# A change to a kernel

A Trainium2 kernel in Tile for eight cores. Each change is traced through the code before it is run; then its result is given, and at the end why.

## The inputs

From the reference program:

~~~python
kernel_name = 'mk_perceiver_d1_seqx_r4_9c2898'
~~~

The reference program's inputs, by name, type and shape, before any split over the cores:

~~~text
x: bfloat16 [16, 64, 1024]
ctx_4096: bfloat16 [16, 1024, 1024]
L0_xattn_x1_scale: bfloat16 [1]
L0_xattn_x1_zp: bfloat16 [1]
L0_xattn_x2_scale: bfloat16 [1]
L0_xattn_x2_zp: bfloat16 [1]
L0_attn_Wqkv: bfloat16 [1024, 1088]
L0_attn_Wo: bfloat16 [1024, 1024]
L0_ffn_weight: bfloat16 [1024, 1024]
L0_ffn_bias: bfloat16 [1024]
L0_ffn_gate_w: bfloat16 [8, 1024]
L0_ffn_in_channel_scale: bfloat16 [8, 1024]
L0_ffn_out_channel_scale: bfloat16 [8, 1024]
~~~

## The kernel

This version passes the check below.

~~~python
import numpy as np
import ml_dtypes
import concourse.tile as tile
from concourse import mybir
from concourse.libnrt import PhysicalAddress, get_dma_mask_from_physical, logical_to_physical_core_id
F32 = mybir.dt.float32
BF = mybir.dt.bfloat16
HF = mybir.dt.float16
ALU = mybir.AluOpType
ACT = mybir.ActivationFunctionType
AX = mybir.AxisListType
ENG = mybir.EngineType
NEG = -1e30
EPS = 1e-5
MAGIC = 1024.0
def input_shard_spec():
    ax = ("core_a", "core_b", "hbm")
    return {"x": (ax, None, None), "ctx_4096": (ax, None, None), "L0_ffn_weight": (ax, None)}
def _consts():
    bf = ml_dtypes.bfloat16
    r = np.arange(64)
    mB = np.where(r[None, :] > r[:, None], NEG, 0.0)
    slopes = 2.0 ** (-0.25 * (np.arange(32) + 1.0))
    def pad(m):
        o = np.zeros((128, m.shape[1]))
        o[:m.shape[0]] = m
        return o
    dd = np.concatenate([np.eye(64), np.eye(64)], axis=1)
    bl = np.concatenate([dd, np.ones((3, 128))])
    tl = np.concatenate([dd, np.tile(np.tile(r, 2)[None, :], (3, 1))])
    bones = np.kron(np.eye(2), np.ones((64, 64)))
    main = np.concatenate([np.eye(128), pad(mB), pad(mB.T), pad(bl), pad(tl), bones, dd.T], axis=1).astype(bf)
    def split3(v):
        v = v.astype(np.float64)
        hi = v.astype(bf)
        r1 = v - hi.astype(np.float64)
        lo = r1.astype(bf)
        return np.stack([hi, lo, (r1 - lo.astype(np.float64)).astype(bf)])
    order = [hb * 4 + j for j in range(4) for hb in range(8)]
    sB = split3((slopes[order][:, None] * r[None, :]).reshape(-1))
    sT = split3(np.repeat(slopes[order], 64))
    rows = np.concatenate([sB, sT], axis=1).astype(bf)
    return main, rows
def kernel(tc, ins, outs):
    nc = tc.nc
    V, S, G, T = nc.vector, nc.scalar, nc.gpsimd, nc.tensor
    out = outs[0]
    x_d, ctx_d = ins["x"], ins["ctx_4096"]
    wqkv_d, wo_d = ins["L0_attn_Wqkv"], ins["L0_attn_Wo"]
    w_d, bias_d, gw_d = ins["L0_ffn_weight"], ins["L0_ffn_bias"], ins["L0_ffn_gate_w"]
    ics_d, ocs_d = ins["L0_ffn_in_channel_scale"], ins["L0_ffn_out_channel_scale"]
    main_np, rows_np = _consts()
    main_d = nc.inline_tensor(main_np, name="k_main")
    rows_d = nc.inline_tensor(rows_np, name="k_rows")
    with tc.tile_pool(name="sb", bufs=1) as sb, \
         tc.tile_pool(name="ps", bufs=1, space=tile.bass.MemoryType.PSUM) as ps:
        def bank(i, shape, dt=F32):
            return ps.tile(shape, dt, tag=f"bank{i}", name=f"bank{i}")
        def st(shape, dt, name):
            return sb.tile(shape, dt, name=name)
        S.preload_act_table_set("natural_log_exp_and_others")
        def load(q, o, i):
            return q.dma_start(out=o, in_=i)
        x_sb = st([128, 1024], BF, "x_sb")
        sc = st([128, 4], BF, "sc")
        main = st([128, 704], BF, "main")
        wsh = st([128, 1024], BF, "wsh")
        wqkv = st([128, 8, 1088], BF, "wqkv")
        wo = st([128, 8, 1024], BF, "wo")
        bias = st([128, 1024], BF, "bias")
        NCH, CW = 4, 256
        ctx = [st([128, 2, 8, CW], BF, f"ctx{c}") for c in range(NCH)]
        snames = ["L0_xattn_x1_scale", "L0_xattn_x1_zp", "L0_xattn_x2_scale", "L0_xattn_x2_zp"]
        pieces = [(c, k0, b) for c in range(NCH) for k0 in (0, 4) for b in range(2)]
        def load_piece(c, k0, b):
            load(nc.sync, ctx[c][:, b, k0:k0 + 4],
                 ctx_d[b, k0 * 128:(k0 + 4) * 128, c * CW:(c + 1) * CW].rearrange("(kt p) n -> p kt n", p=128))
        load(nc.sync, x_sb[:], x_d[:, :, :].rearrange("b s d -> (b s) d"))
        load(nc.gpsimd, sc[:, 1:2], ins[snames[1]][:].partition_broadcast(128))
        for i in (2, 3, 0):
            load(nc.scalar, sc[:, i:i + 1], ins[snames[i]][:].partition_broadcast(128))
        for p in pieces:
            load_piece(*p)
        cB = st([67, 32, 64], BF, "cB")
        cT = st([67, 32, 64], BF, "cT")
        gw = st([8, 1024], BF, "gw")
        ics = st([8, 1024], BF, "ics")
        ocs = st([8, 1024], BF, "ocs")
        load(nc.sync, main[:, 128:704], main_d[:, 128:704])
        load(nc.sync, gw[:], gw_d[:, :])
        load(nc.sync, cB[64:67].rearrange("p a b -> p (a b)"), rows_d[:, 0:2048])
        load(nc.sync, wsh[:], w_d[:, :])
        for k0, n in ((0, 2), (2, 2), (4, 2), (6, 1), (7, 1)):
            load(nc.sync, wqkv[:, k0:k0 + n], wqkv_d[k0 * 128:(k0 + n) * 128, :].rearrange("(kt p) n -> p kt n", p=128))
        load(nc.sync, cT[64:67].rearrange("p a b -> p (a b)"), rows_d[:, 2048:4096])
        load(nc.sync, ics[:], ics_d[:, :])
        load(nc.sync, ocs[:], ocs_d[:, :])
        wo_v = wo_d[:, :].rearrange("(g blk d) n -> g d blk n", g=4, blk=8)
        for g in range(4):
            load(nc.sync, wo[g * 32:(g + 1) * 32], wo_v[g])
        load(nc.sync, bias[:], bias_d[:].partition_broadcast(128))
        load(nc.gpsimd, main[:, 0:128], main_d[:, 0:128])
        ident = main[:, 0:128]
        blh = main[0:67, 256:384]
        tlh = main[0:67, 384:512]
        bones = main[:, 512:640]
        dd = main[:, 640:704]
        epst = st([128, 1], F32, "epst")
        vs = st([128, 2, 2, 32], BF, "vs")
        scf = st([128, 4], F32, "scf")
        s1, z1, s2, z2 = (scf[:, i:i + 1] for i in range(4))
        der = st([128, 8], F32, "der")
        inv1, inv2, zm1, zm2, s12, nsz = (der[:, i:i + 1] for i in range(6))
        bn1 = st([128, 2, 6], F32, "bn1")
        bn2 = st([128, 4, 6], F32, "bn2")
        mv1 = st([128, 2], F32, "mv1")
        mv2 = st([128, 2], F32, "mv2")
        lr1 = st([128, 2], F32, "lr1")
        lr2 = st([128, 2], F32, "lr2")
        ab = st([128, 2], F32, "ab")
        qa = st([128, 1024], HF, "qa")
        q1c = st([128, 1024], HF, "q1c")
        rs = st([128, 2], F32, "rs")
        identh = st([128, 128], HF, "identh")
        q1T = st([128, 8, 128], HF, "q1T")
        xb = st([128, 1024], F32, "xb")
        x1 = st([128, 1024], F32, "x1")
        gwT = st([128, 8, 10], BF, "gwT")
        gm = st([8, 1], F32, "gm")
        onesm = st([128, 128], BF, "onesm")
        wmine = st([128, 1024], BF, "wmine")
        wT = st([128, 1024], BF, "wT")
        wall = st([128, 8, 1024], BF, "wall")
        every = st([128, 8, 1024], BF, "every")
        mine = st([128, 1024], BF, "mine")
        xn = st([128, 1024], BF, "xn2")
        xT = st([128, 8, 128], BF, "xT2")
        dvar = st([128, 128], F32, "dvar")
        r2b = st([128, 128], F32, "r2b")
        ones32 = st([128, 128], F32, "ones32")
        wk4 = st([128, 8, 4, 32], BF, "wk4")
        qT = st([128, 8, 128], BF, "qT")
        kT = st([128, 128], BF, "kT")
        nm = st([128, 32], F32, "nm")
        dg = st([128, 4, 8, 64], BF, "dg")
        PT = st([128, 4, 8, 64], BF, "PT")
        rd = st([128, 4, 256], F32, "rd")
        aT = st([128, 8, 128], BF, "aT")
        onesb = st([128, 1], BF, "onesb")
        def rstd(lr, var, **kw):
            S.activation(lr[:, 0:1], var, ACT.Ln, bias=epst[:], **kw)
            S.activation(lr[:, 1:2], lr[:, 0:1], ACT.Exp, scale=-0.5)
            return lr[:, 1:2]
        def qscale(i, eng, lo=0, hi=4):
            c, k0, b = pieces[i]
            raw = ctx[c][:, b, k0 + lo:k0 + hi]
            if eng is not S:
                eng.tensor_scalar(raw.bitcast(HF), raw, inv2, zm2, ALU.mult, ALU.add)
            else:
                S.activation(raw.bitcast(HF), raw, ACT.Identity, bias=zm2, scale=inv2)
        def qclip(i, eng, lo=0, hi=4):
            c, k0, b = pieces[i]
            qf = ctx[c][:, b, k0 + lo:k0 + hi].bitcast(HF)
            eng.tensor_scalar(qf, qf, MAGIC, MAGIC + 255.0, ALU.max, ALU.min)
        def filler(n, o):
            for _ in range(n):
                T.matmul(o, lhsT=ident, rhs=x_sb[:, 0:256], start=True, stop=True, skip_group_check=True)
        def s1_mm(c, k0):
            for kt in range(k0, k0 + 4):
                for b in range(2):
                    T.matmul(acc[c][b * 64:(b + 1) * 64], lhsT=q1T[:, kt, b * 64:(b + 1) * 64], rhs=ctx[c][:, b, kt].bitcast(HF),
                             start=kt == 0, stop=kt == 7)
        def evac1(c):
            sl = slice(c * CW, (c + 1) * CW)
            V.scalar_tensor_tensor(x1[:, sl], acc[c][:], s12, xb[:, sl], ALU.mult, ALU.add)
        def stats1(c):
            V.bn_stats(bn2[:, c], x1[:, c * CW:(c + 1) * CW])
        with tc.manual_schedule(engines={ENG.PE, ENG.Activation, ENG.DVE}), \
             tc.collective(replica_groups=[list(range(8))], shared_outs=[wall[:], every[:]], sems=5) as cc:
            with tc.manual_schedule(engines={ENG.Pool}):
                V.memset(epst[:], EPS)
                G.memset(onesb[:], 1.0 / 1024.0)
                G.memset(onesm[:], 1.0 / 1024.0)
                G.memset(gwT[:, :, 8:9], 1.0 / 1024.0)
                G.memset(gwT[:, :, 9:10], -1.0 / 1024.0)
                G.memset(ones32[:], 1.0)
                V.memset(vs[:], 0.0)
                V.memset(vs[0:64, 0, 1], 1.0)
                V.memset(vs[64:128, 1, 1], 1.0)
                for i in range(2):
                    V.bn_stats(bn1[:, i], x_sb[:, i * 512:(i + 1) * 512])
                V.bn_aggr(mv1[:], bn1[:])
                m1, r1 = mv1[:, 0:1], rstd(lr1, mv1[:, 1:2])
                V.tensor_copy(scf[:, 2:4], sc[:, 2:4])
                V.reciprocal(inv2, s2)
                V.tensor_scalar(zm2, z2, MAGIC, None, ALU.add)
                qscale(0, V)
                qscale(1, S)
                V.tensor_copy(scf[:, 0:2], sc[:, 0:2])
                V.reciprocal(inv1, s1)
                V.tensor_scalar(zm1, z1, MAGIC, None, ALU.add)
                qclip(0, V)
                V.tensor_tensor(ab[:, 0:1], r1, inv1, ALU.mult)
                V.tensor_tensor(s12, s1, s2, ALU.mult)
                V.scalar_tensor_tensor(ab[:, 1:2], ab[:, 0:1], m1, zm1, ALU.mult, ALU.subtract)
                V.scalar_tensor_tensor(nsz, s12, -1.0, zm2, ALU.mult, ALU.mult)
                V.tensor_scalar(qa[:], x_sb[:], ab[:, 0:1], ab[:, 1:2], ALU.mult, ALU.subtract)
                qscale(2, S)
                qscale(3, G)
                V.tensor_copy(identh[:], ident)
                V.tensor_scalar(qa[:], qa[:], MAGIC, MAGIC + 255.0, ALU.max, ALU.min)
                qclip(1, V)
                V.tensor_scalar(q1c[:], qa[:], zm1, None, ALU.subtract)
                fb = bank(7, [128, 256])
                for _ in range(21):
                    T.matmul(fb[:, 0:128], lhsT=ident, rhs=ident, start=True, stop=True, skip_group_check=True)
                qt = bank(4, [128, 8, 128], HF)
                for kt in range(8):
                    T.transpose(qt[:, kt], q1c[:, kt * 128:(kt + 1) * 128], identh[:])
                filler(4, fb[:])
                qscale(4, V)
                qclip(2, V)
                qscale(5, S)
                qscale(6, S)
                qclip(4, V)
                V.tensor_copy(q1T[:, 0:4], qt[:, 0:4])
                V.tensor_copy(q1T[:, 4:8], qt[:, 4:8])
                ones = st([128, 1], HF, "ones")
                G.memset(ones[:], 1.0)
                onef = st([128, 1], F32, "onef")
                G.memset(onef[:], 1.0)
                rsp = bank(5, [128, 1])
                acc = [bank(c, [128, CW]) for c in range(NCH)]
                qclip(3, V)
                qscale(7, G)
                s1_mm(0, 0)
                for kt in range(8):
                    T.matmul(rsp[:], lhsT=q1T[:, kt], rhs=ones[:], start=kt == 0, stop=kt == 7)
                filler(2, fb[:])
                qclip(5, V)
                qclip(6, V)
                qclip(7, V)
                V.tensor_tensor(rs[:, 1:2], rsp[:], nsz, ALU.mult)
                for c in range(4):
                    sl = slice(c * 256, c * 256 + 256)
                    G.tensor_scalar(xb[:, sl], x_sb[:, sl], onef[:], rs[:, 1:2], ALU.mult, ALU.add)
                s1_mm(0, 4)
                filler(1, fb[:])
                qscale(8, S)
                qscale(9, S)
                qclip(8, V)
                s1_mm(1, 0)
                filler(1, fb[:])
                qscale(10, S)
                evac1(0)
                qclip(9, V)
                qscale(11, V)
                stats1(0)
                s1_mm(1, 4)
                filler(2, fb[:])
                qscale(12, S)
                qscale(13, G)
                evac1(1)
                qclip(10, V)
                s1_mm(2, 0)
                filler(1, fb[:])
                qclip(11, V)
                s1_mm(2, 4)
                filler(3, fb[:])
                qscale(14, S)
                gwc = st([8, 1024], BF, "gwc")
                S.activation(gwc[:], gw[:], ACT.Identity, scale=-1.0 / 1024.0, accum_out=gm[:])
                S.activation(gwc[:], gw[:], ACT.Identity, bias=gm[:])
                qclip(12, V)
                qclip(13, V)
                s1_mm(3, 0)
                qscale(15, V)
                qclip(14, V)
                qclip(15, V, 0, 2)
                qclip(15, V, 2, 4)
                evac1(2)
                stats1(1)
                s1_mm(3, 4)
                evac1(3)
                stats1(2)
                stats1(3)
                tpw = bank(7, [128, 8, 128], BF)
                for ht in range(8):
                    T.transpose(tpw[:, ht], wsh[:, ht * 128:(ht + 1) * 128], ident)
                S.copy(wT[:], tpw[:].rearrange("p a b -> p (a b)"))
                G.tensor_copy(cB[0:64], main[0:64, 128:192].unsqueeze(1).to_broadcast([64, 32, 64]))
                G.tensor_copy(cT[0:64], main[0:64, 192:256].unsqueeze(1).to_broadcast([64, 32, 64]))
            sB = []
            def sB_const(j):
                s = bank(4 + j, [128, 8, 64])
                T.matmul(s[:], lhsT=blh, rhs=cB[:, j * 8:(j + 1) * 8], start=True, stop=False, skip_group_check=True)
                sB.append(s)
            for j in range(3):
                sB_const(j)
            tpg = bank(3, [128, 8, 8], BF)
            for kt in range(8):
                T.transpose(tpg[:, kt], gwc[:, kt * 128:(kt + 1) * 128], ident[0:8, 0:8])
            S.copy(gwT[:, :, 0:8], tpg[:])
            sB_const(3)
            V.bn_aggr(mv2[:], bn2[:])
            m2 = mv2[:, 0:1]
            V.tensor_scalar(xn[:, 0:512], x1[:, 0:512], m2, None, ALU.subtract)
            V.tensor_scalar(xn[:, 512:1024], x1[:, 512:1024], m2, None, ALU.subtract)
            V.tensor_scalar(dvar[:], ident, mv2[:, 1:2], None, ALU.mult)
            r2 = rstd(lr2, mv2[:, 1:2])
            tpa = [bank(0, [128, 4, 128], BF), bank(2, [128, 4, 128], BF)]
            varb = bank(1, [128, 128])
            def x_T(kt):
                T.transpose(tpa[kt // 4][:, kt % 4], xn[:, kt * 128:(kt + 1) * 128], ident)
            for kt in range(8):
                x_T(kt)
            V.tensor_copy(xT[:, 0:4], tpa[0][:])
            V.tensor_copy(xT[:, 4:8], tpa[1][:])
            T.matmul(varb[:], lhsT=ones32[:], rhs=dvar[:], start=True, stop=True)
            S.activation(r2b[:], varb[:], ACT.Ln, bias=epst[:])
            S.activation(r2b[:], r2b[:], ACT.Exp, scale=-0.5)
            kv = bank(1, [128, 512])
            for k0, n in ((0, 2), (2, 2), (4, 2), (6, 1), (7, 1)):
                G.tensor_copy(wk4[:, k0:k0 + n], wqkv[:, k0:k0 + n, 1024:1056].unsqueeze(2).to_broadcast([128, n, 4, 32]))
            qpb = [bank(2, [128, 1, 128]), bank(0, [128, 3, 128]), bank(3, [128, 4, 128])]
            qp = [(qpb[0], 0)] + [(qpb[1], i) for i in range(3)] + [(qpb[2], i) for i in range(4)]
            def kv_mm(kt):
                T.matmul(kv[:, 0:128], lhsT=wk4[:, kt].rearrange("p a b -> p (a b)"), rhs=xT[:, kt], start=kt == 0, stop=kt == 7, skip_group_check=True)
                T.matmul(kv[:, 128:160], lhsT=xT[:, kt], rhs=wqkv[:, kt, 1056:1088], start=False, stop=kt == 7, skip_group_check=True)
            def q_mm(ms, kt):
                for m in ms:
                    T.matmul(qp[m][0][:, qp[m][1]], lhsT=wqkv[:, kt, m * 128:(m + 1) * 128], rhs=xT[:, kt],
                             start=kt == 0 and qp[m][1] == 0, stop=kt == 7, skip_group_check=True)
            for kt in range(8):
                q_mm((4, 5, 6, 7), kt)
                if kt >= 2:
                    kv_mm(kt - 2)
                if kt == 3:
                    q_mm((0, 1, 2, 3), 0)
                if kt == 5:
                    q_mm((0, 1, 2, 3), 1)
                    q_mm((0, 1, 2, 3), 2)
                    q_mm((0, 1, 2, 3), 3)
            kv_mm(6)
            kv_mm(7)
            for ms in ((1, 2, 3), (0,)):
                for kt in range(4, 8):
                    q_mm(ms, kt)
            V.scalar_tensor_tensor(kT[:], kv[:, 0:128], 32.0 ** -0.5, r2b[:], ALU.mult, ALU.mult)
            for b in range(2):
                bp = slice(b * 64, (b + 1) * 64)
                S.activation(vs[bp, b, 0], kv[bp, 128:160], ACT.Copy, scale=r2[bp])
            S.activation(wmine[:], wT[:], ACT.Sign)
            for i, (h0, n) in ((2, (4, 4)), (1, (1, 3)), (0, (0, 1))):
                V.tensor_tensor(qT[:, h0:h0 + n], qpb[i][:], r2b[:].unsqueeze(1).to_broadcast([128, n, 128]), ALU.mult)
            sT = [bank(j, [128, 8, 64]) for j in range(4)]
            def sT_const(j):
                T.matmul(sT[j][:], lhsT=tlh, rhs=cT[:, j * 8:(j + 1) * 8], start=True, stop=False, skip_group_check=True)
            for hb in (4, 5, 6, 7, 1, 2, 3, 0):
                for j in range(4):
                    for b in range(2):
                        jp, bq = slice(32 * j, 32 * j + 32), slice(64 * b, 64 * b + 64)
                        T.matmul(sB[j][bq, hb], lhsT=qT[jp, hb, bq], rhs=kT[jp, bq], start=False, stop=hb == 0,
                                 skip_group_check=True, tile_position=(32 * j, 64 * b))
            for j in range(4):
                sT_const(j)
            def sT_qk(j):
                for b in range(2):
                    jp, bq = slice(32 * j, 32 * j + 32), slice(64 * b, 64 * b + 64)
                    T.matmul(sT[j][bq], lhsT=kT[jp, bq], rhs=qT[jp, :, bq], start=False, stop=False,
                             skip_group_check=True, tile_position=(32 * j, 64 * b))
            pv = [None] * 4
            def vmax(j):
                V.tensor_reduce(nm[:, j * 8:(j + 1) * 8], sB[j][:], AX.X, ALU.max, negate=True)
            def diag(j, eng, h0, n):
                if eng is S:
                    for h in range(h0, h0 + n):
                        S.activation(dg[:, j, h], dd, ACT.Copy, scale=nm[:, j * 8 + h:j * 8 + h + 1])
                    return
                eng.tensor_tensor(dg[:, j, h0:h0 + n], dd.unsqueeze(1).to_broadcast([128, n, 64]),
                                  nm[:, j * 8 + h0:j * 8 + h0 + n].unsqueeze(2).to_broadcast([128, n, 64]), ALU.mult)
            def sub_max(j):
                T.matmul(sT[j][:], lhsT=bones, rhs=dg[:, j], start=False, stop=True, skip_group_check=True)
            def exp(j):
                S.activation(PT[:, j], sT[j][:], ACT.Exp)
            def PV(j):
                if j == 0:
                    pv[j] = (pv4[:, 0:256], bank(5, [128, 256])[:])
                else:
                    t = bank((None, 6, 7, 5)[j], [128, 512])
                    pv[j] = (t[:, 0:256], t[:, 256:512])
                for i in range(2):
                    for h in range(2):
                        for b in range(2):
                            o = h * 128 + b * 64
                            for g in range(4):
                                T.matmul(pv[j][i][g * 32:(g + 1) * 32, o:o + 64], lhsT=vs[:, b, 1 - i], rhs=PT[:, j, 2 * g + h],
                                         start=True, stop=True, skip_group_check=True, tile_position=(0, 32 * g))
            def norm(j, parts=1):
                n = 256 // parts
                sls = [slice(i * n, i * n + n) for i in range(parts)]
                for sl in sls:
                    S.activation(rd[:, j, sl], pv[j][0][:, sl], ACT.Ln)
                for sl in sls:
                    S.activation(rd[:, j, sl], rd[:, j, sl], ACT.Exp, scale=-1.0)
                for i, sl in enumerate(sls):
                    o = aT[:, j:j + 5:4] if parts == 1 else aT[:, j + 4 * i:j + 4 * i + 1]
                    V.tensor_tensor(o, pv[j][1][:, sl].rearrange("p (a b) -> p a b", b=128),
                                    rd[:, j, sl].rearrange("p (a b) -> p a b", b=128), ALU.mult)
            def Wo(c, j, ii=(0, 1), hh=(0, 4)):
                for i in ii:
                    for blk in [j + h for h in hh]:
                        T.matmul(op_of[c, i], lhsT=wo[:, blk, (2 * c + i) * 128:(2 * c + i + 1) * 128], rhs=aT[:, blk],
                                 start=blk == 0 and (i == 0 or c == 3), stop=blk == 7 and c < 3, skip_group_check=True)
            def x1_T(c, ii=(0, 1)):
                for i in ii:
                    T.matmul(op_of[c, i], lhsT=xn[:, (2 * c + i) * 128:(2 * c + i + 1) * 128], rhs=ident,
                             start=False, stop=True, skip_group_check=True)
            vmax(0)
            diag(0, G, 0, 5)
            diag(0, S, 5, 3)
            for j in range(4):
                sT_qk(j)
            vmax(1)
            diag(1, G, 2, 4)
            diag(1, S, 6, 2)
            inc = cc.remote_dma_broadcast_einops(
                wall[:], wmine[:],
                remote_sem=cc.sems[0], repeat="R p f -> S p R f")
            cc.wait_inc(cc.sems[0], inc, acquire=[wall[:]])
            vmax(2)
            diag(1, V, 0, 2)
            vmax(3)
            diag(2, G, 4, 4)
            diag(2, V, 0, 4)
            diag(3, G, 3, 5)
            diag(3, V, 0, 3)
            pv4 = bank(4, [128, 512])
            def pf(n):
                for _ in range(n):
                    T.matmul(pv4[:, 264:512], lhsT=ident, rhs=main[:, 0:248], start=True, stop=True, skip_group_check=True)
            pf(1)
            sub_max(0)
            exp(0)
            pf(2)
            sub_max(1)
            exp(1)
            pf(1)
            PV(0)
            sub_max(2)
            norm(0, 2)
            exp(2)
            PV(1)
            sub_max(3)
            exp(3)
            norm(1)
            opb = [bank((4, 1, 2, 3)[c], [128, 2, 128]) for c in range(4)]
            op7 = bank(0, [128, 128])
            op_of = {(c, i): opb[c][:, i] for c in range(4) for i in range(2)}
            op_of[3, 1] = op7[:]
            Wo(0, 0, hh=(0,))
            Wo(1, 0, hh=(0,))
            Wo(0, 0, hh=(4,))
            Wo(1, 0, hh=(4,))
            PV(2)
            norm(2)
            Wo(2, 0)
            Wo(3, 0)
            PV(3)
            norm(3)
            for c in range(4):
                Wo(c, 1)
            Wo(0, 2)
            Wo(1, 2)
            x3T = st([128, 8, 128], BF, "x3T")
            sqT = st([128, 8, 128], BF, "sqT")
            Wo(0, 3)
            Wo(1, 3)
            Wo(2, 2)
            Wo(2, 3)
            for i in range(2):
                Wo(3, 2, (i,))
                Wo(3, 3, (i,))
                x1_T(3, (i,))
            lg = bank(6, [128, 10])
            ss = bank(7, [128, 1])
            def logit(c):
                for kt in (2 * c, 2 * c + 1):
                    T.matmul(lg[:], lhsT=x3T[:, kt], rhs=gwT[:, kt], start=kt == 0, stop=kt == 7)
            def sumsq(c):
                for kt in (2 * c, 2 * c + 1):
                    T.matmul(ss[:], lhsT=sqT[:, kt], rhs=onesb[:, 0:1], start=kt == 0, stop=kt == 7)
            def evac(eng, k2, src):
                (S.copy if eng is S else V.tensor_copy)(x3T[:, k2], src)
            def square(eng, k2):
                eng.tensor_tensor(sqT[:, k2], x3T[:, k2], x3T[:, k2], ALU.mult)
            def evac_add(c):
                k2 = slice(2 * c, 2 * c + 2)
                V.tensor_tensor(x3T[:, k2], opb[c][:], xT[:, k2], ALU.add)
            evac_add(0)
            square(G, slice(0, 2))
            evac_add(1)
            S.activation(sqT[:, 2:4], x3T[:, 2:4], ACT.Square)
            evac_add(2)
            evac(S, 6, op_of[3, 0])
            square(V, slice(4, 6))
            square(V, 6)
            evac(S, 7, op_of[3, 1])
            S.activation(sqT[:, 7], op_of[3, 1], ACT.Square)
            mb = bank(1, [128, 128])
            def mean(c):
                for kt in (2 * c, 2 * c + 1):
                    T.matmul(mb[:], lhsT=onesm[:], rhs=x3T[:, kt], start=kt == 0, stop=kt == 7)
            x2t = bank(5, [128, 8, 128], BF)
            ff = bank(2, [128, 256])
            logit(0)
            logit(1)
            sumsq(0)
            sumsq(1)
            mean(0)
            mean(1)
            logit(2)
            sumsq(2)
            logit(3)
            sumsq(3)
            mean(2)
            mean(3)
            for kt in range(8):
                T.transpose(x2t[:, kt], x3T[:, kt], ident)
            r3t = st([128, 2], F32, "r3t")
            nvar, r3 = r3t[:, 0:1], r3t[:, 1:2]
            nmx = st([128, 2], F32, "nmx")
            lgr = st([128, 8], BF, "lgr")
            E_ = st([128, 8], BF, "E_")
            Z = st([128, 4], F32, "Z")
            mbs = st([128, 128], BF, "mbs")
            V.tensor_scalar(nvar, lg[:, 8:9], lg[:, 9:10], EPS, ALU.mult, ALU.add)
            S.activation(r3, ss[:], ACT.Ln, bias=nvar)
            S.activation(r3, r3, ACT.Exp, scale=-0.5)
            V.tensor_reduce(nmx[:, 0:1], lg[:, 0:8], AX.X, ALU.max, negate=True)
            lgs = st([128, 8], F32, "lgs")
            V.tensor_scalar(lgs[:], lg[:, 0:8], nmx[:, 0:1], None, ALU.add)
            S.copy(mbs[:], mb[:])
            V.tensor_scalar(lgr[:], lgs[:], r3, None, ALU.mult)
            x2b = st([128, 1024], BF, "x2b")
            def resid(half):
                sl = slice(half * 512, half * 512 + 512)
                V.scalar_tensor_tensor(x2b[:, sl], x2t[:, half * 4:half * 4 + 4].rearrange("p a b -> p (a b)"), m2, bias[:, sl],
                                       ALU.add, ALU.add)
            x3c = st([128, 8, 128], BF, "x3c")
            for h in range(2):
                V.tensor_tensor(x3c[:, 4 * h:4 * h + 4], x3T[:, 4 * h:4 * h + 4], mbs[:].unsqueeze(1).to_broadcast([128, 4, 128]), ALU.subtract)
            rp = bank(3, [8, 128], BF)
            T.transpose(rp[:], lgr[:], ident)
            filler(2, ff[:])
            ET = st([8, 128], BF, "ET")
            S.activation(ET[:], rp[:], ACT.Exp)
            S.activation(E_[:], lgr[:], ACT.Exp, accum_out=Z[:, 0:1])
            V.reciprocal(Z[:, 1:2], Z[:, 0:1])
            G.tensor_scalar(Z[:, 3:4], r3, Z[:, 1:2], Z[:, 1:2], ALU.mult, ALU.mult)
            xsT = st([128, 8, 128], BF, "xsT")
            isp = [bank(0, [128, 2, 128]), bank(2, [128, 2, 128]), bank(1, [128, 4, 128])]
            for kt in (0, 1, 4, 5, 6, 7, 2, 3):
                o = isp[2][:, kt - 4] if kt >= 4 else isp[kt // 2][:, kt % 2]
                T.matmul(o, lhsT=ics[:, kt * 128:(kt + 1) * 128], rhs=ET[:], start=True, stop=True)
            isb = st([128, 4, 128], BF, "isb")
            S.copy(isb[:, 0:2], isp[2][:, 0:2])
            S.copy(isb[:, 2:4], isp[2][:, 2:4])
            for q in range(4):
                k2 = slice(2 * q, 2 * q + 2)
                V.tensor_tensor(xsT[:, k2], isp[q][:] if q < 2 else isb[:, 2 * q - 4:2 * q - 2], x3c[:, k2], ALU.mult)
            osc = st([128, 1024], F32, "osc")
            def oscale(half):
                sl = slice(half * 512, half * 512 + 512)
                osp = bank(4 if half == 0 else 3, [128, 512])
                T.matmul(osp[:], lhsT=ET[:], rhs=ocs[:, sl], start=True, stop=True)
                S.activation(osc[:, sl], osp[:], ACT.Copy, scale=Z[:, 3:4])
            resid(0)
            oscale(0)
            tmp = st([128, 1024], BF, "tmp")
            for c in range(4):
                sl = slice(c * 256, c * 256 + 256)
                y = bank((6, 7, 0, 1)[c], [128, 2, 128])
                for kt in range(8):
                    T.matmul(y[:], lhsT=xsT[:, kt], rhs=wall[:, 2 * c:2 * c + 2, kt * 128:(kt + 1) * 128], start=kt == 0, stop=kt == 7)
                V.tensor_tensor(tmp[:, sl], y[:].rearrange("p a b -> p (a b)"), osc[:, sl], ALU.mult)
                V.tensor_tensor(mine[:, sl], tmp[:, sl], x2b[:, sl], ALU.add)
                if c == 1:
                    oscale(1)
                    resid(1)
            outv = out[:, :, :].rearrange("(r b) s d -> (b s) r d", r=8)
            for arm in tc.SwitchCoreId([ENG.Pool, ENG.SP], n=128):
                rank = arm.logical % 8
                root = PhysicalAddress.from_phys(
                    logical_to_physical_core_id(arm.logical - rank, arm.node_id_4), node_id=arm.node_id_4)
                if rank == 0:
                    cc.wait_entry_barrier(synchronizes=[every[:]])
                    for c in range(4):
                        sl = slice(c * 256, c * 256 + 256)
                        mask = 0
                        tot = 0
                        for r in range(1, 8):
                            ph = logical_to_physical_core_id(arm.logical + r, arm.node_id_4)
                            tot += bin(get_dma_mask_from_physical(ph, int(arm) % 128)).count("1")
                        if c == 0:
                            nc.sync.dma_start(out=outv[:, 0, sl], in_=mine[:, sl])
                            sl1 = slice(256, 512)
                            nc.sync.dma_start(out=outv[:, 0, sl1], in_=mine[:, sl1])
                        elif c > 1:
                            nc.sync.dma_start(out=outv[:, 0, sl], in_=mine[:, sl])
                        cc.wait_inc(cc.sems[1 + c], tot, acquire=[every[:, :, sl]])
                        nc.sync.dma_start(out=outv[:, 1:8, sl], in_=every[:, 1:8, sl])
                else:
                    m = get_dma_mask_from_physical(int(arm) % 128, root.phys)
                    for c in range(4):
                        sl = slice(c * 256, c * 256 + 256)
                        cc.remote_dma(every[:, rank, sl], mine[:, sl], remote_sem=cc.sems[1 + c],
                                      pid=root.pnc, routing_id=root.rid, dma_engine_mask=m)
~~~

## The check

Each version is built for the chip and then run in the instruction-level simulator with its race detector on. The run must end, and the outputs must be finite and agree with the reference within bounds. A version can fail by a data race, a semaphore race, a deadlock, NaN or inf, wrong values, a read of memory that it has not written, or a refusal by the build. The simulator fills memory that was never written with NaN and refuses most reads of bytes that still belong to an earlier tile. Tile gives a tile its slot at its first write; tiles of one tag take their slots in the order in which the code first writes them, while other ready work may be reordered; a deadlock over slots is found when the kernel is built.

## Change 1, to the kernel above

~~~diff
--- before.py
+++ after.py
@@ -36,7 +36,7 @@
         r1 = v - hi.astype(np.float64)
         lo = r1.astype(bf)
         return np.stack([hi, lo, (r1 - lo.astype(np.float64)).astype(bf)])
-    order = [hb * 4 + j for j in range(4) for hb in range(8)]
+    order = [((1 - g // 2) * 4 + i) * 4 + 2 * (g % 2) + jj for g in range(4) for jj in range(2) for i in range(4)]
     sB = split3((slopes[order][:, None] * r[None, :]).reshape(-1))
     sT = split3(np.repeat(slopes[order], 64))
     rows = np.concatenate([sB, sT], axis=1).astype(bf)
@@ -95,9 +95,10 @@
         load(nc.sync, cT[64:67].rearrange("p a b -> p (a b)"), rows_d[:, 2048:4096])
         load(nc.sync, ics[:], ics_d[:, :])
         load(nc.sync, ocs[:], ocs_d[:, :])
-        wo_v = wo_d[:, :].rearrange("(g blk d) n -> g d blk n", g=4, blk=8)
-        for g in range(4):
-            load(nc.sync, wo[g * 32:(g + 1) * 32], wo_v[g])
+        wo_v = wo_d[:, :].rearrange("(half i j d) n -> half i d j n", half=2, i=4, j=4)
+        for half in (1, 0):
+            for i in range(4):
+                load(nc.sync, wo[i * 32:(i + 1) * 32, half * 4:half * 4 + 4], wo_v[half, i])
         load(nc.sync, bias[:], bias_d[:].partition_broadcast(128))
         load(nc.gpsimd, main[:, 0:128], main_d[:, 0:128])
         ident = main[:, 0:128]
@@ -147,6 +148,7 @@
         rd = st([128, 4, 256], F32, "rd")
         aT = st([128, 8, 128], BF, "aT")
         onesb = st([128, 1], BF, "onesb")
+        zer = st([128, 128], BF, "zer")
         def rstd(lr, var, **kw):
             S.activation(lr[:, 0:1], var, ACT.Ln, bias=epst[:], **kw)
             S.activation(lr[:, 1:2], lr[:, 0:1], ACT.Exp, scale=-0.5)
@@ -179,6 +181,7 @@
              tc.collective(replica_groups=[list(range(8))], shared_outs=[wall[:], every[:]], sems=5) as cc:
             with tc.manual_schedule(engines={ENG.Pool}):
                 V.memset(epst[:], EPS)
+                G.memset(zer[:], 0.0)
                 G.memset(onesb[:], 1.0 / 1024.0)
                 G.memset(onesm[:], 1.0 / 1024.0)
                 G.memset(gwT[:, :, 8:9], 1.0 / 1024.0)
@@ -346,29 +349,40 @@
             for ms in ((1, 2, 3), (0,)):
                 for kt in range(4, 8):
                     q_mm(ms, kt)
+            def q_evac(i, h0, n):
+                V.tensor_tensor(qT[:, h0:h0 + n], qpb[i][:], r2b[:].unsqueeze(1).to_broadcast([128, n, 128]), ALU.mult)
+            q_evac(2, 4, 4)
             V.scalar_tensor_tensor(kT[:], kv[:, 0:128], 32.0 ** -0.5, r2b[:], ALU.mult, ALU.mult)
             for b in range(2):
                 bp = slice(b * 64, (b + 1) * 64)
                 S.activation(vs[bp, b, 0], kv[bp, 128:160], ACT.Copy, scale=r2[bp])
             S.activation(wmine[:], wT[:], ACT.Sign)
-            for i, (h0, n) in ((2, (4, 4)), (1, (1, 3)), (0, (0, 1))):
-                V.tensor_tensor(qT[:, h0:h0 + n], qpb[i][:], r2b[:].unsqueeze(1).to_broadcast([128, n, 128]), ALU.mult)
-            sT = [bank(j, [128, 8, 64]) for j in range(4)]
+            sT = [bank(j, [128, 8, 64]) for j in (3, 1, 0, 2)]
+            def part(t):
+                T.matmul(t[:, 0], lhsT=zer[:], rhs=ident[:, 0:64], start=False, stop=False, skip_group_check=True)
             def sT_const(j):
                 T.matmul(sT[j][:], lhsT=tlh, rhs=cT[:, j * 8:(j + 1) * 8], start=True, stop=False, skip_group_check=True)
-            for hb in (4, 5, 6, 7, 1, 2, 3, 0):
-                for j in range(4):
-                    for b in range(2):
-                        jp, bq = slice(32 * j, 32 * j + 32), slice(64 * b, 64 * b + 64)
-                        T.matmul(sB[j][bq, hb], lhsT=qT[jp, hb, bq], rhs=kT[jp, bq], start=False, stop=hb == 0,
-                                 skip_group_check=True, tile_position=(32 * j, 64 * b))
-            for j in range(4):
-                sT_const(j)
-            def sT_qk(j):
-                for b in range(2):
-                    jp, bq = slice(32 * j, 32 * j + 32), slice(64 * b, 64 * b + 64)
-                    T.matmul(sT[j][bq], lhsT=kT[jp, bq], rhs=qT[jp, :, bq], start=False, stop=False,
-                             skip_group_check=True, tile_position=(32 * j, 64 * b))
+            def scores(half):
+                for jj in range(2):
+                    if jj:
+                        part(sB[2 * (1 - half)])
+                    for i in ((1, 2, 3, 0) if half == 0 else range(4)):
+                        for j in (jj, jj + 2):
+                            g = 2 * (1 - half) + j // 2
+                            for b in range(2):
+                                jp, bq = slice(32 * j, 32 * j + 32), slice(64 * b, 64 * b + 64)
+                                T.matmul(sB[g][bq, jj * 4 + i], lhsT=qT[jp, half * 4 + i, bq], rhs=kT[jp, bq], start=False,
+                                         stop=jj == 1, skip_group_check=True, tile_position=(32 * j, 64 * b))
+            def sT_qk(half):
+                for jj in range(2):
+                    if jj:
+                        part(sT[2 * (1 - half)])
+                    for j in (jj, jj + 2):
+                        g = 2 * (1 - half) + j // 2
+                        for b in range(2):
+                            jp, bq = slice(32 * j, 32 * j + 32), slice(64 * b, 64 * b + 64)
+                            T.matmul(sT[g][bq, jj * 4:jj * 4 + 4], lhsT=kT[jp, bq], rhs=qT[jp, half * 4:half * 4 + 4, bq],
+                                     start=False, stop=False, skip_group_check=True, tile_position=(32 * j, 64 * b))
             pv = [None] * 4
             def vmax(j):
                 V.tensor_reduce(nm[:, j * 8:(j + 1) * 8], sB[j][:], AX.X, ALU.max, negate=True)
@@ -394,8 +408,9 @@
                         for b in range(2):
                             o = h * 128 + b * 64
                             for g in range(4):
-                                T.matmul(pv[j][i][g * 32:(g + 1) * 32, o:o + 64], lhsT=vs[:, b, 1 - i], rhs=PT[:, j, 2 * g + h],
+                                T.matmul(pv[j][i][g * 32:(g + 1) * 32, o:o + 64], lhsT=vs[:, b, 1 - i], rhs=PT[:, j, 4 * h + g],
                                          start=True, stop=True, skip_group_check=True, tile_position=(0, 32 * g))
+            BLK = (4, 6, 0, 2)
             def norm(j, parts=1):
                 n = 256 // parts
                 sls = [slice(i * n, i * n + n) for i in range(parts)]
@@ -404,24 +419,33 @@
                 for sl in sls:
                     S.activation(rd[:, j, sl], rd[:, j, sl], ACT.Exp, scale=-1.0)
                 for i, sl in enumerate(sls):
-                    o = aT[:, j:j + 5:4] if parts == 1 else aT[:, j + 4 * i:j + 4 * i + 1]
+                    b0 = BLK[j] + i
+                    o = aT[:, b0:b0 + 2 // parts]
                     V.tensor_tensor(o, pv[j][1][:, sl].rearrange("p (a b) -> p a b", b=128),
                                     rd[:, j, sl].rearrange("p (a b) -> p a b", b=128), ALU.mult)
-            def Wo(c, j, ii=(0, 1), hh=(0, 4)):
+            def Wo(c, j, ii=(0, 1), hh=(0, 1)):
                 for i in ii:
-                    for blk in [j + h for h in hh]:
+                    for blk in [BLK[j] + h for h in hh]:
                         T.matmul(op_of[c, i], lhsT=wo[:, blk, (2 * c + i) * 128:(2 * c + i + 1) * 128], rhs=aT[:, blk],
-                                 start=blk == 0 and (i == 0 or c == 3), stop=blk == 7 and c < 3, skip_group_check=True)
+                                 start=blk == 4 and (i == 0 or c == 3), stop=blk == 3 and c < 3, skip_group_check=True)
             def x1_T(c, ii=(0, 1)):
                 for i in ii:
                     T.matmul(op_of[c, i], lhsT=xn[:, (2 * c + i) * 128:(2 * c + i + 1) * 128], rhs=ident,
                              start=False, stop=True, skip_group_check=True)
+            scores(1)
+            sT_const(0)
+            sT_const(1)
+            sT_qk(1)
+            q_evac(1, 1, 3)
             vmax(0)
             diag(0, G, 0, 5)
             diag(0, S, 5, 3)
-            for j in range(4):
-                sT_qk(j)
+            q_evac(0, 0, 1)
             vmax(1)
+            scores(0)
+            sT_const(2)
+            sT_const(3)
+            sT_qk(0)
             diag(1, G, 2, 4)
             diag(1, S, 6, 2)
             inc = cc.remote_dma_broadcast_einops(
@@ -454,14 +478,14 @@
             sub_max(3)
             exp(3)
             norm(1)
-            opb = [bank((4, 1, 2, 3)[c], [128, 2, 128]) for c in range(4)]
-            op7 = bank(0, [128, 128])
+            opb = [bank((4, 1, 0, 3)[c], [128, 2, 128]) for c in range(4)]
+            op7 = bank(2, [128, 128])
             op_of = {(c, i): opb[c][:, i] for c in range(4) for i in range(2)}
             op_of[3, 1] = op7[:]
             Wo(0, 0, hh=(0,))
             Wo(1, 0, hh=(0,))
-            Wo(0, 0, hh=(4,))
-            Wo(1, 0, hh=(4,))
+            Wo(0, 0, hh=(1,))
+            Wo(1, 0, hh=(1,))
             PV(2)
             norm(2)
             Wo(2, 0)
~~~

### Trace

1. The diff, in order.
   - `order` is rewritten, so the slope rows of `cB`/`cT` are permuted.
   - `wo` is loaded by eight DMAs through a new view.
   - `zer` [128,128] BF is added, with a Pool memset.
   - `qT` evacuation becomes `q_evac`, with the part for `qpb[2]` ahead of `kT`.
   - `sT` takes banks (3,1,0,2).
   - `part`, `scores(half)` and `sT_qk(half)` replace the old loops.
   - `PV` reads `PT[:, j, 4*h+g]`.
   - `BLK`, `norm` and `Wo` get new block indices and new start/stop tests.
   - Issue order changes around `vmax(0)` and `vmax(1)`.
   - `opb` takes banks (4,1,0,3) and `op7` takes bank 2.

2. Do the score slots match the slopes? `order` index g*8+jj*4+i names head ((1-g//2)*4+i)*4+2*(g%2)+jj. `scores` writes `sB[g][bq, jj*4+i]` from `qT[jp, half*4+i]` with g = 2*(1-half)+j//2, and head (half*4+i)*4+j.
   - First trip, half=1, jj=0, j=0, i=0: g=0, slot 0, head 16. `order[0]` = (1*4+0)*4+0 = 16.
   - Middle, half=1, jj=1, j=3, i=2: g=1, slot 6, head 27. `order[14]` = 6*4+2+1 = 27.
   - Last, half=0, jj=1, j=3, i=0: g=3, slot 4, head 3. `order[28]` = 0+2+1 = 3.

   `sT_qk` puts four blocks in slots jj*4..jj*4+3, the same map. Its output [64,4,64] matches its rhs [32,4,64].

3. Does the output projection follow? In `PV`, slot 4h+g means jj=h and i=g. It lands on partitions 32i, column block h, and `norm` stores it at `aT[:, BLK[j]+h]`. The `wo` view puts row ((half*4+i)*4+j)*32+d at partition 32i+d, block half*4+j. Group 0 gives blocks 4 and 5, group 1 gives 6 and 7, group 2 gives 0 and 1, group 3 gives 2 and 3. These equal `BLK` = (4,6,0,2) plus h. With parts=2, `2 // parts` is 1 block per 128 columns. With parts=1 it is 2 blocks for 256. The eight loads cover 4 partition groups × 2 halves, so all of `wo` is written.

4. Are the `Wo` flags right? The first block issued for every c is 4. `Wo(0,0,hh=(0,))` issues i=0 with start and i=1 without. The start clears bits over the whole bank, so i=1 overwrites its clear columns. Block 5 then accumulates. `Wo(2,0)` runs i=0 blocks 4,5 and then i=1 blocks 4,5, with only the very first a start. For c=3 the two outputs sit in banks 3 and 2, and each gets its own start. The last block is 3, through `Wo(c,3)`. For c=3 the stop comes from `x1_T`. No partial sum is cleared.

5. Previously `sB[j]` received row tile j alone. Now `sB[0]` receives row tiles 0 and 1, and `sB[1]` receives 2 and 3. The Trainium skill's PSUM page says writes from different row tiles into one bank × quadrant can collide. What separates them? For half=1 the queue is: j=0 and j=2 (banks 4 and 5), then `part(sB[0])`, then j=1 and j=3. `part` has lhsT [128,128], so it occupies all four row groups and all columns of the array. Tile (0,·) or (64,·) must have left its sub-arrays before `part` uses them, and tile (32,·) or (96,·) needs sub-arrays `part` holds. So bank 5 is separated too, although `part` writes only bank 4. The Trainium skill's TensorE page adds that matmuls start and complete in program order. Within one jj the two j values use different banks, and the two b values use different partition halves.

6. The same question at the other joints.
   - Before `scores(1)` stand full-array `q_mm` calls, and after it `sT_const(0)`, full width with K=67.
   - `sT_qk(1)` has `part(sT[0])` between row tiles 0,2 and 1,3.
   - It ends on row tiles 1,3 in banks 3 and 1. `scores(0)` then begins with tiles 0,2 in banks 6 and 7, so no bank is shared.
   - `scores(0)` has `part(sB[2])`, then `sT_const(2)` and `sT_const(3)`, then `sT_qk(0)` with `part(sT[2])`.
   - After that come `pf(1)` and `sub_max(0)`, K=128.

   Every pair sharing a bank has a full-height matmul between.

7. Does `part` change values? It adds `zer.T @ ident[:,0:64]` = 0 with start=False onto slot 0, whose bits the const matmul set. `zer` is memset on Pool before use and Tile orders the read. `ident` is loaded and finite. The output [128,64] is fp32, and both operands are BF in SBUF.

8. Slots and possible deadlock. `sT[0]` (bank 3) is first written after `q_evac(2,4,4)`. `sT[1]` (bank 1) follows the `kT` and `vs` reads of `kv`. `sT[2]` (bank 0) needs `q_evac(1,1,3)`, and `sT[3]` (bank 2) needs `q_evac(0,0,1)`. Both evacuations are traced after the `bank()` calls but before the first writes of `sT[2]` and `sT[3]`. DVE order is q_evac(2), kT, q_evac(1), vmax(0), q_evac(0), vmax(1). PE order is scores(1), const 0/1, qk(1), scores(0), const 2/3, qk(0). `vmax(0)` waits for `scores(1)`, which needs only q_evac(2) and kT. `scores(0)` waits for q_evac(0), which stands behind `vmax(0)`. There is no cycle. ACT issues the `vs` copies and Sign before diag(0,S), which waits on `vmax(0)`.

9. Could DVE read a bank PE is writing? `vmax(0)` reads bank 4 and `vmax(1)` bank 5, each after PE's writes to it, while PE can be in other banks, such as 3 and 1 or 6 and 7. No later `part` touches banks 4 or 5. q_evac(1) and q_evac(0) read banks 0 and 2, whose next PE writers wait for release.

10. Late banks. `opb[1]` (1) follows exp(1), `opb[2]` (0) exp(2), `opb[3]` (3) exp(0), and `op7` (2) exp(3). All are issued before the first `Wo`. Then `ff` (2) follows the two ACT reads of `op7`, `isp[0]` (0) follows evac_add(2), and `rp` (3) follows the ACT copy of `op_of[3,0]`. Readers precede writers, and Tile supplies the waits. The 256 B of `zer` is small growth.

11. Forecast. Head permutation, slopes, projection blocks and flags agree, and slot order has no cycle. The riskiest access is the second row tile into `sB[1]`, `sB[3]`, `sT[1]` and `sT[3]`, where `part` writes the neighbouring bank. The line that closes it is `T.matmul(t[:, 0], lhsT=zer[:], ...)`, because it takes the full array. What remains is a chance that the checker demands the separator in the same bank. A pass is expected.

Verdict before the run: it passes the check (chance of passing: 85 in 100).

### Result

The version failed with a data race.

~~~text
concourse.bass_interp.WorkerRaceCondition: Worker process crashed during simulation: 1 (exit code 1), 2 (exit code 1), 3 (exit code 1), 4 (exit code 1), 5 (exit code 1), 6 (exit code 1), 7 (exit code 1), 8 (exit code 1)
Worker 1 raised bass_rust.PsumBankConflict: PSUM bank conflict (core 0): PE WRITE(bank4_427) and the earlier PE WRITE(bank4_427) both use PSUM bank 1, partitions 0-31, and nothing orders them: the earlier instruction is PE instruction #473 and engine PE is only synchronized with PE instructions through #415. PSUM collision: two Tensor Engine matmuls from different row tiles (stationary operands at SBUF partitions 0 and 32, tiling mode 32x64) write the same PSUM bank quadrant (partitions 0-63 and 0-63) without ordering. The PE array runs different row tiles of one tiling mode concurrently; on t [cut]
Prior Instruction I-577 :  PE Matmult out=[dt.float32@bank4_427_set+192:[[512, 64], [1, 64]]] in=[dt.bfloat16@kT_193_set:[[128, 32], [1, 64]], dt.bfloat16@qT_192_set+896:[[1024, 32], [1, 64]]] start_tensor_calc=False stop_tensor_calc=False tile_size=(32, 64) tile_position=(0, 0) ldweights=False  layer=timed_kernel
Current Instruction I-582 :  PE Matmult out=[dt.float32@bank4_427_set+256:[[512, 64], [1, 64]]] in=[dt.bfloat16@kT_193_set+4096:[[128, 32], [1, 64]], dt.bfloat16@qT_192_set+33280:[[1024, 32], [1, 64]]] start_tensor_calc=False stop_tensor_calc=True tile_size=(32, 64) tile_position=(32, 0) ldweights=False  layer=timed_kernel
Prior Instruction Traceback:
File "kernel.py", line 435, in kernel
scores(1)
File "kernel.py", line 374, in scores
T.matmul(sB[g][bq, jj * 4 + i], lhsT=qT[jp, half * 4 + i, bq], rhs=kT[jp, bq], start=False,
~~~

## Trying a fix

Step 5 raises the row-tile hazard and wrongly closes it with `part`. I-577 (#473) writes slot 3 of `sB[0]` from row tile 0; I-582 writes slot 4 from row tile 32. Both are in `scores(1)`. The offsets 192 and 256 leave four instructions between them, likely two stores for b=1 and j=2, one more for j=2, and `part`, so the separator was in this very bank and was not accepted. The message, cut after "on t", wants PE synchronized past #473; it is only through #415, likely `kv_mm(7)`, reached through the wait for `kT`. The fault came with two row tiles per bank in the new `scores` and `sT_qk`. The repair tried here supplies a real wait: another engine reads the bank after the first row tile, and the second row tile's writes wait for that read. All four pairs of banks get it.

~~~diff
--- before.py
+++ after.py
@@ -149,5 +149,5 @@
         aT = st([128, 8, 128], BF, "aT")
         onesb = st([128, 1], BF, "onesb")
-        zer = st([128, 128], BF, "zer")
+        joined = st([128, 8, 1], F32, "joined")
         def rstd(lr, var, **kw):
             S.activation(lr[:, 0:1], var, ACT.Ln, bias=epst[:], **kw)
@@ -182,5 +182,4 @@
             with tc.manual_schedule(engines={ENG.Pool}):
                 V.memset(epst[:], EPS)
-                G.memset(zer[:], 0.0)
                 G.memset(onesb[:], 1.0 / 1024.0)
                 G.memset(onesm[:], 1.0 / 1024.0)
@@ -359,6 +358,7 @@
             S.activation(wmine[:], wT[:], ACT.Sign)
             sT = [bank(j, [128, 8, 64]) for j in (3, 1, 0, 2)]
-            def part(t):
-                T.matmul(t[:, 0], lhsT=zer[:], rhs=ident[:, 0:64], start=False, stop=False, skip_group_check=True)
+            def part(ts):
+                for t in ts:
+                    V.tensor_copy(joined[:], t[:, :, 0:1])
             def sT_const(j):
                 T.matmul(sT[j][:], lhsT=tlh, rhs=cT[:, j * 8:(j + 1) * 8], start=True, stop=False, skip_group_check=True)
@@ -366,5 +366,5 @@
                 for jj in range(2):
                     if jj:
-                        part(sB[2 * (1 - half)])
+                        part(sB[2 * (1 - half):2 * (1 - half) + 2])
                     for i in ((1, 2, 3, 0) if half == 0 else range(4)):
                         for j in (jj, jj + 2):
@@ -377,5 +377,5 @@
                 for jj in range(2):
                     if jj:
-                        part(sT[2 * (1 - half)])
+                        part(sT[2 * (1 - half):2 * (1 - half) + 2])
                     for j in (jj, jj + 2):
                         g = 2 * (1 - half) + j // 2
~~~

Each VectorE copy touches all eight slots and 128 partitions, so it waits for the first row tile and the second waits for it, in both banks. Eight small copies are added; every slot read already holds its constant. DVE order stays free of cycles: the first four copies need only `q_evac(2, 4, 4)`, `kT` and the `vs` reads, the last four follow `vmax(1)`. The remaining risk is a read in an open accumulation group, or another hidden pair. Chance of passing: 85 in 100.

The patched version passed the check.

The pass bears out that a VectorE read of each shared bank, with the waits around it, is order the check accepts. The patch cures the fault at all four joints, though the patched version was not run on a chip and no joint was tested alone. It keeps the regrouping by half and gives up TensorE running on across each joint without waiting for VectorE. One correction: "The offsets 192 and 256 leave four instructions between them" should name the ids, I-577 and I-582.

## Why change 1 failed

The deciding rule is the one the message states: two row tiles of one tiling mode that write one PSUM bank quadrant need ordering. A matmul that adds zero over the full array does not count as ordering for the detector, even in the same bank. The Trainium skill's PSUM page leaves this synchronisation to software.

In the original, `T.matmul(sB[j][bq, hb]...` gave each row tile its own bank, so none was needed.

On a chip, the same page records error 1004 or wrong sums for unsynchronised row tiles in one bank × quadrant. Whether this version would have met either was not tried, so harm is unclear.

The trace in hindsight. Step 5 reached the right hazard and closed it wrongly: "`part` has lhsT [128,128], so it occupies all four row groups". It assumed that occupying the array makes later row tiles wait for earlier PSUM writes, and it supported this with the TensorE page's program-order completion. The PSUM page it cited leaves the synchronisation of different row tiles to software. The completion signals that page names are a semaphore increment attached to the producing instruction and one on a drain, and `part` is neither.

The printed diff shows the loss of protection: one bank per j in the old loop, `j // 2` in the new one.

Step 6 repeats the error when it takes "Every pair sharing a bank has a full-height matmul between" as enough: that describes the issue order, and issue order is not the ordering required. The later joints, in `scores(0)` and in both `sT_qk` calls, rest on it too. The failing run stopped before it judged them, and the patched version puts a VectorE read at each.

Step 11 named the right kind of access as riskiest, a second row tile into a shared bank, but listed only `sB[1]`, `sB[3]`, `sT[1]` and `sT[3]` and left out `sB[0]`, where the fault was reported. It located the doubt in which bank the separator writes, and that was not the issue. Its claim that the `part` matmul "closes it, because it takes the full array" is the false step 5 again.

To carry over. When a change packs matmuls from different row tiles of one tiling mode into one PSUM bank × quadrant, look for a wait on the completion of the earlier group, direct or through another engine's access to the bank, or an explicit drain, before the later group writes, or keep each row tile in its own bank. Do not accept an intervening full-array matmul as ordering.
